# A change to a kernel

A Trainium2 kernel in raw Bass. Each change is traced through the code before it is run; then its result is given, and at the end why.

## The inputs

From the reference program:

~~~python
kernel_name = 'mk_flamingo_gated_d2_seqx_r8_1cd242'
~~~

The reference program's inputs, by name, type and shape:

~~~text
x: float32 [32, 128, 128]
ctx_1024: float32 [32, 77, 128]
g_xattn: float32 [2]
g_ffn: float32 [2]
L0_xattn_wq: float32 [128, 1024]
L0_xattn_wk: float32 [128, 1024]
L0_xattn_wv: float32 [128, 1024]
L0_xattn_wo: float32 [1024, 128]
L0_xattn_bo: float32 [128]
L0_xattn_w1: float32 [128, 512]
L0_xattn_b1: float32 [512]
L0_xattn_w2: float32 [512, 128]
L0_xattn_b2: float32 [128]
L0_xattn_ln1_g: float32 [128]
L0_xattn_ln1_b: float32 [128]
L0_xattn_ln2_g: float32 [128]
L0_xattn_ln2_b: float32 [128]
L0_ffn_gate_w: float32 [64, 128]
L0_ffn_gate_bias: float32 [64]
L0_ffn_Wg: float32 [64, 88, 128]
L0_ffn_Wu: float32 [64, 88, 128]
L0_ffn_Wd: float32 [64, 128, 88]
L0_ffn_Sg: float32 [176, 128]
L0_ffn_Su: float32 [176, 128]
L0_ffn_Sd: float32 [128, 176]
L1_xattn_Wq: float32 [32, 128]
L1_xattn_bq: float32 [32]
L1_xattn_Wk: float32 [32, 128]
L1_xattn_bk: float32 [32]
L1_xattn_Wv: float32 [128, 128]
L1_xattn_bv: float32 [128]
L1_ffn_scale: float32 [128]
L1_ffn_gate_w: float32 [16, 128]
L1_ffn_gate_b: float32 [16]
L1_ffn_mlp1_w: float32 [16, 256, 128]
L1_ffn_mlp1_b: float32 [16, 256]
L1_ffn_mlp2_w: float32 [16, 128, 128]
L1_ffn_mlp2_b: float32 [16, 128]
~~~

## The kernel

This version passes the check below. Parts that the changes do not touch are left out, as marked.

~~~python
import math
from contextlib import ExitStack
import numpy as np
import concourse.bass as bass
from concourse import mybir
F32 = mybir.dt.float32
BF16 = mybir.dt.bfloat16
I32 = mybir.dt.int32
U32 = mybir.dt.uint32
ALU = mybir.AluOpType
ACT = mybir.ActivationFunctionType
AX_X = mybir.AxisListType.X
P = 128
D = 128
B = 32
NC_CTX = 77
H, DH = 16, 64
INNER = H * DH
MLP = 512
E, NG, EI = 64, 8, 88
TOPK, TOPG = 8, 4
E1, K1 = 16, 4
QK = 32
EPS = 1e-5
CHUNKS = 2
TC = B // CHUNKS
G = 4
GC = TC // G
SLOTS = TC * P * TOPK // P + E
SS = SLOTS // G
ROW = D + E
BIG = 65536.0
GONE = -1e30
LIMIT, ALPHA = 7.0, 1.702
V_LN1G, V_LN1B, V_LN2G, V_LN2B, V_B1, V_SCALE, V_BM1 = 0, 1, 2, 3, 4, 8, 9
V_BQ, V_BK, V_GATES, V_END = 25, 26, 27, 31
R_LN1G, R_LN1B, R_BO, R_B2, R_BV, R_GBIAS, R_GB1, R_END = 0, 128, 256, 384, 512, 640, 704, 720
C_ID, C_UP, C_STEP, C_SLOT, C_HOT = 0, 128, 256, 272, 274
class Steps:
    def __init__(self, sem, eng):
        self.sem, self.eng, self.base, self.k = sem, eng, 0, 0
    def done(self, ins):
        ins.then_inc(self.sem, 1)
        self.k += 1
    def wait(self):
        self.eng.wait_ge(self.sem, self.base + self.k)
    def step(self, ins):
        self.done(ins)
        self.wait()
    def loop(self, lo, hi, body, per):
        start = self.base + self.k
        with self.eng.Fori(lo, hi) as i:
            self.base, self.k = (i - lo) * per + start, 0
            body(i)
            assert self.k == per, self.k
        self.base, self.k = start + (hi - lo) * per, 0
def build(nc, a):
    one = lambda i: bass.ds(i, 1)
    ctx = ExitStack()
    with ctx:
        def sb(name, shape, dt=F32):
            return ctx.enter_context(nc.sbuf_tensor("sb_" + name, shape, dt))
        def sem(name):
            return ctx.enter_context(nc.semaphore(name))
        X = sb("X", [P, B, D])
        Yf = sb("Y", [P, B * D])
        Y = Yf[:, :].rearrange("p (b d) -> p b d", b=B)
        XR = sb("XR", [P, TC, ROW])
        WGU = sb("WGU", [P, E, 2 * EI])
        RW_ = sb("RW", [P, E * D])
        WD = RW_[0:EI, :].rearrange("p (e d) -> p e d", e=E)
        CTX = RW_[0:NC_CTX, 0:B * D].rearrange("p (b d) -> p b d", b=B)
        WVT = RW_[0:DH, B * D:B * D + H * D].rearrange("p (h d) -> p h d", h=H)
        WO = RW_[0:DH, B * D + H * D:B * D + 2 * H * D].rearrange("p (h d) -> p h d", h=H)
        AW = sb("AW", [P, 4096])
        WQ, WK = AW[:, 0:1024], AW[:, 1024:2048]
        WH = AW[:, 2048:4096].rearrange("p (h d) -> p h d", h=H)
# ... lines 78 to 81 left out
        VEC = sb("VEC", [P, V_END])
        ROWS = sb("ROWS", [P, R_END])
        CON = sb("CON", [P, C_HOT])
        TG = sb("TG", [P, 4])
        GWT = sb("GWT", [P, E])
        SGW = sb("SGW", [P, 4, EI])
        SDW = sb("SDW", [EI, 2, D])
        UPB = sb("UPB", [P, P], BF16)
        ONB = sb("ONB", [P, P], BF16)
        SELB = sb("SELB", [P, TC, E], BF16)
        CSB = sb("CSB", [P, TC, E], BF16)
        POS = sb("POS", [P, B * TOPK], U32)
        TE = sb("TE", [P, CHUNKS, 2], I32)
        TER = sb("TER", [1, CHUNKS * SLOTS], I32)
        ZT = sb("ZT", [P, G * D])
        BS = sb("BS", [P, TC, 6])
        BSC = sb("BSC", [P, TC, 6])
        ST = sb("ST", [P, 7, TC])
        BSX = sb("BSX", [P, TC, 6])
        STX = sb("STX", [P, 3, TC])
        STC = sb("STC", [NC_CTX, 2, TC])
        N2 = sb("N2", [P, 2 * H])
        RN = sb("RN", [P, 2 * H])
        NT = sb("NT", [P, 4, E])
        PAUSE = sb("PAUSE", [P, 1])
        PS = ctx.enter_context(nc.psum_tensor("PS", [P, 8, 512], F32))
        ID = CON[:, C_ID:C_ID + P]
        SQQ, SQK, QN, KN, QT, PB, GB = (A1[:, 1024 * i:1024 * (i + 1)] for i in range(7))
        ZC, VN = RT5[0:NC_CTX, 1024:1024 + D], RT5[0:NC_CTX, 1152:1152 + D]
        QNT, KNT = RT5[:, 1280:1280 + D], RT5[:, 1408:1408 + NC_CTX]
        ZERO = RT5[:, 0:ROW]
        HT = A1[:, 0:2048].rearrange("p (c n) -> p c n", c=4)
        XT = A1[:, 2048:2560]
        TMP = A1[:, 2560:3072]
        SIL = A1[0:EI, 3072:4096].rearrange("p (c n) -> p c n", c=2)
        SHH = A1[0:EI, 4096:5120].rearrange("p (c n) -> p c n", c=2)
        RS, RC, RA, RB, RK = (RT5[:, 1024 * i:1024 * (i + 1)] for i in range(5))
        XB = [A1[:, 768 * i:768 * (i + 1)].rearrange("p (t n) -> p t n", t=G) for i in range(4)]
        EXT = A1[:, 3072:3584]
        ESI = A1[:, 3584:3584 + G * EI].rearrange("p (t n) -> p t n", t=G)
        EH = A1[:, 4096:4096 + G * EI].rearrange("p (t n) -> p t n", t=G)
        EHT = [A1[0:EI, 4608 + 512 * i:5120 + 512 * i] for i in range(2)]
        YB = [A1[:, 5632 + 512 * i:6144 + 512 * i].rearrange("p (t n) -> p t n", t=G) for i in range(2)]
        W1E = RT5[:, 0:2048].rearrange("p (e n) -> p e n", e=E1)
        W2E = RT5[:, 2048:4096].rearrange("p (e n) -> p e n", e=E1)
        LW = RT5[:, 4096:5120]
        WQT, WKT, WVT1, GW1 = LW[:, 0:32], LW[:, 32:64], LW[:, 64:192], LW[:, 192:208]
        B2S = LW[0:48, 208:336]
        HOT = XR[:, :, :].rearrange("p t n -> p (t n)")[:, 0:E1 * P // 2].bitcast(BF16)
        HOTF = AW[:, 0:2048]
        GBUF = [Yf[:, 1024 * i:1024 * (i + 1)] for i in range(4)]
        CG = AW[0:NC_CTX, 0:512].rearrange("p (t n) -> p t n", t=G)
        CT = AW[:, 512:512 + G * NC_CTX]
        KP = AW[0:QK, 1024:1024 + G * NC_CTX]
        VP = AW[0:NC_CTX, 1536:2048].rearrange("p (t n) -> p t n", t=G)
        QP = AW[0:QK, 2048:2560]
        ZS = AW[0:NC_CTX, 2560:3072]
        HM = [A1[:, 512 * i:512 * (i + 1)] for i in range(2)]
        SG = [A1[:, 1024 + 512 * i:1536 + 512 * i] for i in range(2)]
        XTL = A1[:, 2048:2560]
        SX = [A1[:, 3072 + 512 * i:3584 + 512 * i] for i in range(2)]
        AT = A1[:, 4096:4608]
        RED = A1[:, 6656:6656 + D]
        LB = WGU[:, :, :].rearrange("p e n -> p (e n)")
        TT, ZB = LB[:, 0:2048], LB[:, 2048:4096]
        RTF = LB[0:48, 4096:6144]
        RTB = LB[:, 6144:7168].bitcast(BF16)
        GL, GO = (LB[:, 7168 + 320 * i:7488 + 320 * i].rearrange("p (t e) -> p t e", t=TC) for i in range(2))
        GM8 = LB[:, 7808:7936].rearrange("p (t e) -> p t e", t=TC)
        GD, GSA, GSB, GSEL = (LB[:, 7936 + 256 * i:8192 + 256 * i] for i in range(4))
        R48 = LB[:, 8960:9728].rearrange("p (t j e) -> p t j e", t=TC, j=3)
        HIB = LB[:, 9728:9856].bitcast(BF16).rearrange("p (t e) -> p t e", t=TC)
        GSUM = LB[:, 9856:9856 + TC]
        xs = [nc.dram_tensor(f"sorted_rows{c}", [SLOTS * P, ROW], F32).ap() for c in range(CHUNKS)]
        ys = [nc.dram_tensor(f"sorted_out{c}", [SLOTS * P, D], F32).ap() for c in range(CHUNKS)]
        te_d = nc.dram_tensor("slot_experts", [CHUNKS, SLOTS], I32).ap()
# ... lines 158 to 175 left out
        e_ld = [sem(f"ex_load{i}") for i in range(4)]
        e_t, e_te, e_gu, e_si, e_h, e_ht, e_hte, e_y, e_ye = (sem("ex_" + n) for n in (
            "xT", "xT_out", "gu", "silu", "h", "hT", "hT_out", "y", "y_out"))
        e_st = [sem(f"ex_store{i}") for i in range(2)]
        l_g = [sem(f"l2_gather{i}") for i in range(4)]
# ... lines 181 to 189 left out
        def bank(n, k=1, p0=0, p1=P):
            return PS[p0:p1, n:n + k, :].rearrange("p a n -> p (a n)")
        gu_bank = [PS[:, 1 + 2 * u:3 + 2 * u, :].rearrange("p a (c n) -> p (a c) n", c=2) for u in range(2)]
        def chunk_tiles(c):
            return c * TC, (c + 1) * TC
        def slot_experts(eng, c, i):
            return nc.values_load_multi_w_load_instructions(
                TER[0:1, bass.ds(i * G + c * SLOTS, G)], engines=[eng.engine], min_val=0, max_val=E - 1,
                skip_runtime_bounds_check_because="the table holds the lesser of a count and E - 1")[1]
        NGR = B // G
        def t3(x, n=G):
            return x.rearrange("p (t e) -> p t e", t=n)
        def layer2_act(act):
            def attention(c):
                lo, hi = c * GC, (c + 1) * GC
                def projections(g):
                    act.wait_ge(n_t, g + 1)
                    nc.scalar.activation(XTL, bank(0), ACT.Copy).then_inc(n_te, 1)
                    act.wait_ge(n_ct, g + 1)
                    nc.scalar.activation(CT, bank(1)[:, 0:G * NC_CTX], ACT.Copy).then_inc(n_cte, 1)
                    act.wait_ge(n_q, g + 1)
                    nc.scalar.activation(QP, bank(2, 1, 0, QK), ACT.Identity,
                                         bias=VEC[0:QK, V_BQ:V_BQ + 1]).then_inc(n_qe, 1)
                    act.wait_ge(n_kv, g + 1)
                    nc.scalar.activation(KP, bank(3, 1, 0, QK)[:, 0:G * NC_CTX], ACT.Identity,
                                         bias=VEC[0:QK, V_BK:V_BK + 1]).then_inc(n_kpe, 1)
                def scores(g):
                    act.wait_ge(n_s, g + 1)
                    nc.scalar.activation(ZS, bank(5, 1, 0, NC_CTX), ACT.Tanh,
                                         scale=0.5 / math.sqrt(QK)).then_inc(n_se, 1)
# ... lines 220 to 224 left out
            def route(c):
                for i in range(GC):
                    act.wait_ge(n_t2, c * GC + i + 1)
                    nc.scalar.activation(TT[:, i * 512:(i + 1) * 512], bank(i), ACT.Identity,
                                         scale=VEC[:, V_SCALE:V_SCALE + 1]).then_inc(n_t2e, 1)
                act.wait_ge(n_d, c + 1)
                nc.scalar.activation(GSA, GD, ACT.Silu)
                nc.scalar.activation(GSB, GD, ACT.Silu, scale=-1.0).then_inc(n_de, 1)
                for i in range(GC):
                    act.wait_ge(n_rt, c * GC + i + 1)
                    nc.scalar.activation(RTF[:, i * 512:(i + 1) * 512], bank(i, 1, 0, 48), ACT.Copy)
                    nc.scalar.activation(RTB[0:48, i * 512:(i + 1) * 512], bank(i, 1, 0, 48), ACT.Copy).then_inc(n_rte, 1)
            def experts(c):
                lo, hi = c * GC, (c + 1) * GC
                def sums(g):
                    act.wait_ge(l_y, g * E1 + (E1 + 2))
                    nc.scalar.activation(AT, PS[:, one(g % 2 + 4), :].rearrange("p a n -> p (a n)"),
                                         ACT.Copy).then_inc(n_acce, 1)
                def group(g, first=False):
                    for e in range(E1):
                        act.wait_ge(l_hm, g * E1 + (e + 3))
                        act.wait_ge(l_sx, g * E1 + (e + 1))
                        nc.scalar.activation(SG[e % 2], HM[e % 2], ACT.Silu, scale=ALPHA).then_inc(l_sg, 1)
                        if e == 1 and not first:
                            sums(g - 1)
                group(lo, True)
# ... lines 251 to 258 left out
        def layer2_dve(dve, S, bn, tile_stats, add_rows, add_to_x):
# ... lines 260 to 264 left out
                def z(g):
                    for t in range(G):
                        i = (g - lo) * G + t
                        ins = v.tensor_scalar(ZT[:, t * D:(t + 1) * D], X[:, g * G + t, :], mean[:, one(i)],
                                              rstd[:, one(i)], ALU.subtract, ALU.mult)
                    ins.then_inc(n_z, 1)
                def values(g):
                    dve.wait_ge(n_kv, g + 1)
                    v.tensor_tensor(VP, bank(4, 1, 0, NC_CTX).rearrange("p (t n) -> p t n", t=G),
                                    ROWS[0:NC_CTX, R_BV:R_BV + D].unsqueeze(1).to_broadcast([NC_CTX, G, D]),
                                    ALU.add).then_inc(n_vpe, 1)
                def sigmoid(g):
                    dve.wait_ge(n_se, g + 1)
                    v.tensor_scalar(ZS, ZS, 0.5, 0.5, ALU.mult, ALU.add).then_inc(n_sh, 1)
                def x(g):
                    dve.wait_ge(n_o, g + 1)
                    tiles = bass.ds(g * G, G)
                    v.scalar_tensor_tensor(X[:, tiles, :], t3(bank(6)), TG[:, 2:3], X[:, tiles, :], ALU.mult,
                                           ALU.add).then_inc(n_x, 1)
                    dve.wait_ge(n_x, g + 1)
                    bn(X, BS, ([(g - lo) * G + t for t in range(G)], [g * G + t for t in range(G)]))
# ... lines 286 to 289 left out
                def body(g):
                    sigmoid(g)
                    dve.wait_ge(n_t, g + 2)
                    z(g + 2)
                    x(g)
                    values(g + 1)
# ... lines 296 to 305 left out
                def z(g):
                    for t in range(G):
                        i = (g - lo) * G + t
                        ins = v.tensor_scalar(t3(ZB, TC)[:, i, :], X[:, g * G + t, :], mean[:, one(i)],
                                              both[:, one(i)], ALU.subtract, ALU.mult)
                    ins.then_inc(n_z2, 1)
# ... lines 312 to 350 left out
            def experts(c):
                lo, hi = c * GC, (c + 1) * GC
                def x(g):
                    dve.wait_ge(n_f, g + 1)
                    tiles = bass.ds(g * G, G)
                    v.scalar_tensor_tensor(X[:, tiles, :], t3(bank(7)), TG[:, 3:4], X[:, tiles, :], ALU.mult, ALU.add).then_inc(l_fin, 1)
                def group(g, first=False):
                    for e in range(E1 + 2):
# ... lines 359 to 363 left out
                        if e >= 2:
# ... lines 365 to 368 left out
                            v.scalar_tensor_tensor(SX[k % 2], SG[k % 2], (LIMIT + 1.0) / ALPHA, bank(2 + k % 2),
                                                   ALU.mult, ALU.mult).then_inc(l_sx, 1)
                        if e == 5 and not first:
                            x(g - 1)
                        if c + 1 < CHUNKS and e >= 6 and e < 18:
# ... lines 374 to 389 left out
            for i in range(2):
                dve.wait_ge(e_st[i], 16 * (SS // 2) * CHUNKS)
            S.done(v.memset(RTB, 0.0))
            S.done(v.memset(GL[:, :, E1:E1 + 4], GONE))
# ... lines 394 to 397 left out
        def layer2_pe(pe):
            mm = nc.tensor.matmul
            def attention(c):
                lo, hi = c * GC, (c + 1) * GC
                def projections(g, first=False):
# ... lines 403 to 414 left out
                    mm(bank(3, 1, 0, QK)[:, 0:G * NC_CTX], WKT, CT, start=True, stop=True)
                    if not first:
                        pe.wait_ge(n_vpe, g)
                    for t in range(G):
# ... lines 419 to 421 left out
                def scores(g):
                    pe.wait_ge(n_qe, g + 1)
                    pe.wait_ge(n_kpe, g + 1)
                    for t in range(G):
                        ins = mm(PS[0:NC_CTX, 5, t * P:(t + 1) * P], KP[:, t * NC_CTX:(t + 1) * NC_CTX],
                                 QP[:, t * P:(t + 1) * P], start=True, stop=True)
                    ins.then_inc(n_s, 1)
                def out(g):
                    pe.wait_ge(n_sh, g + 1)
                    pe.wait_ge(n_vpe, g + 1)
                    for t in range(G):
                        ins = mm(PS[:, 6, t * D:(t + 1) * D], ZS[:, t * P:(t + 1) * P], VP[:, t, :],
                                 start=True, stop=True)
                    ins.then_inc(n_o, 1)
# ... lines 436 to 459 left out
            def experts(c):
                lo, hi = c * GC, (c + 1) * GC
                def acc(g):
                    return PS[:, one(g % 2 + 4), :].rearrange("p a n -> p (a n)")
                def cols(x, g):
                    return x[:, bass.ds((g - lo) * 512, 512)]
                def sums(g):
                    pe.wait_ge(n_acce, g + 1)
                    for t in range(G):
                        ins = nc.tensor.transpose(PS[:, 7, t * P:(t + 1) * P], AT[:, t * P:(t + 1) * P], ID)
                    ins.then_inc(n_f, 1)
                def group(g, first=False):
                    for e in range(E1 + 3):
# ... lines 473 to 482 left out
                        if e >= 3:
                            k = e - 3
                            pe.wait_ge(l_sx, g * E1 + (k + 3))
                            mm(acc(g), W2E[:, k, :], SX[k % 2], start=False, stop=(k == E1 - 1)).then_inc(l_y, 1)
                        if e == 2 and not first:
                            sums(g - 1)
                pe.wait_ge(n_rte, hi)
# ... lines 490 to 501 left out
        def _(sp):
# ... lines 503 to 526 left out
            def rows_of(t, step):
                return t[bass.ds(step * (G * P), G * P), :].rearrange("(p t) n -> p t n", p=P)
            for c in range(CHUNKS):
                o = c * SS
                for i in range(2):
                    sp.wait_ge(p_sc[i], 16 * TOPK * (TC // 2) * (c + 1))
                def load(i, r):
                    sp.dma_start(XB[r][:, :, :], rows_of(xs[c], i)).then_inc(e_ld[r], 16)
                def store(i, r):
                    sp.wait_ge(e_ye, o + i + 1)
                    sp.dma_start(rows_of(ys[c], i), YB[r % 2][:, :, :]).then_inc(e_st[r % 2], 16)
                if c == 0:
                    sp.wait_ge(r_x, B // G)
                for i in range(4):
                    if c:
                        sp.wait_ge(e_h, o - 4 + i + 2)
                    load(i, i)
                with sp.Fori(0, SS // 4 - 1) as q:
                    for r in range(4):
                        sp.wait_ge(e_h, q * 4 + (o + r + 2))
                        load(q * 4 + (r + 4), r)
                        store(q * 4 + r, r)
                for r in range(4):
                    store(SS - 4 + r, r)
            sp.wait_ge(l_dve, 1)
            sp.dma_start(CG[:, :, :], a["ctx"][:, 0:G, :]).then_inc(l_cg, 16)
# ... lines 553 to 562 left out
        def _(pool):
            def rows(c):
                if c:
                    for i in range(2):
                        pool.wait_ge(p_sc[i], 16 * TOPK * (TC // 2) * c)
                with pool.Fori(c * GC, (c + 1) * GC) as g:
                    pool.wait_ge(r_z, g + 1)
                    dst = XR[:, bass.ds(g * G - c * TC, G), 0:D]
                    nc.gpsimd.tensor_copy(dst, ZT[:, :].rearrange("p (t d) -> p t d", t=G)).then_inc(r_zc, 1)
# ... lines 572 to 589 left out
            def gather(c):
                lo, hi = chunk_tiles(c)
                for i in range(2):
                    pool.wait_ge(e_st[i], 16 * (SS // 2) * (c + 1))
                for b in range(lo, hi):
                    r = b % 4
# ... lines 596 to 608 left out
        def _(act):
            S = Steps(astep, act)
            act.wait_ge(ld_c, 48)
            nc.scalar.activation(TG[:], VEC[:, V_GATES:V_GATES + 4], ACT.Tanh).then_inc(gates, 1)
            for i in range(4):
                act.wait_ge(wh_mm, i + 1)
                nc.scalar.activation(AW[:, 2048 + 512 * i:2560 + 512 * i], bank(1 + i), ACT.Copy).then_inc(wh_ok, 1)
            def attention(c):
                lo, hi = chunk_tiles(c)
                def qk_in(b):
                    act.wait_ge(a_t, b + 1)
                    nc.scalar.activation(QNT, PS[:, 0, 0:P], ACT.Identity,
                                         bias=VEC[:, V_LN1B:V_LN1B + 1], scale=VEC[:, V_LN1G:V_LN1G + 1])
                    nc.scalar.activation(KNT, PS[:, 0, P:P + NC_CTX], ACT.Identity,
                                         bias=VEC[:, V_LN1B:V_LN1B + 1],
                                         scale=VEC[:, V_LN1G:V_LN1G + 1]).then_inc(a_qk, 1)
                def q_sq(b):
                    act.wait_ge(a_q, b + 1)
                    nc.scalar.activation(SQQ, bank(1, 2), ACT.Square).then_inc(a_sq, 1)
                def k_sq(b):
                    act.wait_ge(a_k, b + 1)
                    nc.scalar.activation(SQK[0:NC_CTX, :], bank(3, 2, 0, NC_CTX), ACT.Square).then_inc(a_sq, 1)
                def roots(b, j):
                    act.wait_ge(a_n2, b * 2 + (1 + j))
                    h = slice(j * H, (j + 1) * H)
                    nc.scalar.activation(RN[:, h], N2[:, h], ACT.Sqrt).then_inc(a_rt, 1)
                def out2(ready, done, dst, b):
                    act.wait_ge(ready, b + 1)
                    nc.scalar.activation(dst, bank(5, 2), ACT.Copy).then_inc(done, 1)
                def g_out(b, j):
                    act.wait_ge(a_g, b * 2 + (1 + j))
                    nc.scalar.activation(GB[:, 512 * j:512 * (j + 1)], bank(5 + j), ACT.Copy).then_inc(a_ge, 1)
                qk_in(lo)
                q_sq(lo)
# ... lines 643 to 659 left out
            def mlp(c):
                lo, hi = c * GC, (c + 1) * GC
                def z_out(g):
                    act.wait_ge(m_t, g + 1)
                    nc.scalar.activation(XT, bank(0), ACT.Identity, bias=VEC[:, V_LN2B:V_LN2B + 1],
                                         scale=VEC[:, V_LN2G:V_LN2G + 1]).then_inc(m_te, 1)
                def gelu(g):
                    for n in range(4):
                        act.wait_ge(m_h, g * 4 + (n + 1))
                        nc.scalar.activation(HT[:, n, :], bank(1 + n), ACT.Gelu,
                                             bias=VEC[:, V_B1 + n:V_B1 + n + 1]).then_inc(m_he, 1)
                z_out(lo)
                gelu(lo)
                with act.Fori(lo, hi - 1) as g:
                    z_out(g + 1)
                    gelu(g + 1)
            def route(c):
                lo, hi = c * GC, (c + 1) * GC
                def z_out(g):
                    act.wait_ge(r_t, g + 1)
                    nc.scalar.activation(XT, bank(0), ACT.Copy).then_inc(r_te, 1)
                def silus(g):
                    for n in range(2):
                        act.wait_ge(r_gu, g * 2 + (n + 1))
                        nc.scalar.activation(SIL[:, n, :], bank(1 + 2 * n, 1, 0, EI), ACT.Silu).then_inc(r_si, 1)
                z_out(lo)
                silus(lo)
                with act.Fori(lo, hi - 1) as g:
                    z_out(g + 1)
                    silus(g + 1)
                act.wait_ge(r_le, (c + 1) * GC)
                nc.scalar.activation(RS, RS, ACT.Sigmoid).then_inc(t_s, 1)
                act.wait_ge(t_rank, c + 1)
                nc.scalar.activation(RA, bank(5, 2), ACT.Copy)
                nc.scalar.activation(NT[:, 1, :], bank(7)[:, 0:E], ACT.Copy).then_inc(t_rout, 1)
            def experts(c):
                o = c * SS
                def x_out(i):
                    act.wait_ge(e_t, o + i + 1)
                    nc.scalar.activation(EXT, bank(0), ACT.Copy).then_inc(e_te, 1)
                def silu(i, u):
                    act.wait_ge(e_gu, o + i + 1)
                    act.wait_ge(e_h, o + i + 1)
                    nc.scalar.activation(ESI, gu_bank[u][:, :, 0:EI], ACT.Silu).then_inc(e_si, 1)
                def y_out(i, u, first=False):
                    act.wait_ge(e_y, o + i + 1)
                    if not first:
                        act.wait_ge(e_st[u], i * 8 + (16 * (o // 2) - 8 * u))
                    nc.scalar.activation(YB[u][:, :, :].rearrange("p t n -> p (t n)"), bank(6 + u),
                                         ACT.Copy).then_inc(e_ye, 1)
                x_out(0)
                silu(0, 0)
                x_out(1)
                silu(1, 1)
                x_out(2)
                def body(i, r, first=False):
                    x_out(i + 2)
                    silu(i + 1, (r + 1) % 2)
                    y_out(i - 1, (r - 1) % 2, first)
                body(1, 1, c == 0)
                body(2, 2, c == 0)
                if c == 0:
                    act.wait_ge(t_rw, CHUNKS)
                    for dst, name in ((W1E, "w1e"), (W2E, "w2e"), (WQT, "wqT1"), (WKT, "wkT1"), (WVT1, "wvT1"),
                                      (GW1, "gw1"), (B2S, "b2s")):
                        act.dma_start(dst, a[name]).then_inc(ld_l, 16)
                    act.dma_start(HOTF, a["hot"]).then_inc(ld_hot, 16)
                with act.Fori(0, (SS - 8) // 4) as q:
                    for r in range(4):
                        body(q * 4 + (3 + r), 3 + r)
                i = 3 + (SS - 8)
                while i + 2 < SS:
                    body(i, i % 4)
                    i += 1
                silu(SS - 1, 1)
                y_out(SS - 3, 1)
                y_out(SS - 2, 0)
                y_out(SS - 1, 1)
            for c in range(CHUNKS):
                attention(c)
                mlp(c)
                route(c)
            for c in range(CHUNKS):
                experts(c)
            layer2_act(act)
        @block.vector
        def _(dve):
            v = nc.vector
            S = Steps(dstep, dve)
            v.memset(ZERO, 0.0)
            S.done(v.memset(N2[:], 1.0))
            S.done(v.memset(ONB[:], 1.0))
            S.done(v.memset(NT[:, 3, :], 1.0))
            dve.wait_ge(ld_c, 48)
            v.tensor_copy(UPB[:], CON[:, C_UP:C_UP + P]).then_inc(cbf, 1)
            dve.sem_inc(a_y, 1)
            dve.sem_inc(m_x, 1)
            dve.wait_ge(ld_x[0], 32)
            dve.wait_ge(gates, 1)
            def rsqrt(dst, src, tmp):
                S.step(v.tensor_scalar(tmp.bitcast(I32), src.bitcast(I32), 1, None, ALU.logical_shift_right))
                S.step(v.tensor_scalar(dst.bitcast(I32), tmp.bitcast(I32), -1, 0x5F3759DF, ALU.mult, ALU.add))
                for _ in range(3):
                    S.step(v.scalar_tensor_tensor(tmp, dst, -0.5, dst, ALU.mult, ALU.mult))
                    S.step(v.tensor_tensor(tmp, tmp, src, ALU.mult))
                    S.step(v.scalar_tensor_tensor(dst, tmp, 1.5, dst, ALU.add, ALU.mult))
            def norms(stats, mean, inv, work, twice=False):
                f = lambda k: stats[:, :, k]
                n = 2 if twice else 1
                w, t = work[:, 0:2], work[:, 2:4]
                S.done(v.tensor_tensor(mean, f(1), f(4), ALU.add))
                S.done(v.tensor_tensor(t[:, 0], f(1), f(4), ALU.subtract))
                S.step(v.tensor_tensor(w[:, 1], f(2), f(5), ALU.add))
                S.done(v.tensor_scalar(mean, mean, 0.5, None, ALU.mult))
                S.step(v.scalar_tensor_tensor(t[:, 0], t[:, 0], 0.25, t[:, 0], ALU.mult, ALU.mult))
                S.step(v.scalar_tensor_tensor(w[:, 1], w[:, 1], 1.0 / D, t[:, 0], ALU.mult, ALU.add))
                S.step(v.tensor_scalar(w[:, 0], w[:, 1], EPS, None, ALU.add))
                if twice:
                    S.step(v.scalar_tensor_tensor(w[:, 1], w[:, 0], EPS, w[:, 1], ALU.mult, ALU.add))
                rsqrt(inv[:, 0:n], w[:, 0:n], t[:, 0:n])
            def bn(src, dst, places):
                v.memset(PAUSE[:], 0.0)
                for i, j in zip(*places):
                    ins = v.bn_stats(dst[:, i, :], src[:, j, :])
                S.done(ins)
            mean, rstd = ST[:, 0, :], ST[:, 1, :]
            k = slice(0, NC_CTX)
            def tile_stats(tiles, rms=False):
                S.wait()
                norms(BS[:, tiles, :], mean[:, tiles], ST[:, 1:3, tiles], ST[:, 3:7, tiles], rms)
            def first_stats():
                def four(q):
                    for j in range(G):
                        v.bn_stats(BSX[:, q * G + j, :], X[:, q * G + j, :])
                        ins = v.bn_stats(BSC[k, q * G + j, :], CTX[:, q * G + j, :])
                    S.done(ins)
                S.loop(0, TC // G, four, 1)
            def attention_stats():
                S.wait()
                norms(BSX, STX[:, 0, :], STX[:, 1:3, :], ST[:, 3:7, :], True)
                norms(BSC[k], STC[:, 0, :], STC[:, 1:2, :], ST[k, 3:7, :])
            def attention(c):
# ... lines 802 to 804 left out
                def z(b):
                    i = b - lo
                    v.tensor_scalar(ZT[:, 0:D], X[:, b, :], meanx[:, one(i)], bothx[:, one(i)], ALU.subtract, ALU.mult)
                    v.tensor_scalar(ZC, CTX[:, b, :], meanc[:, one(i)], rstdc[:, one(i)],
                                    ALU.subtract, ALU.mult).then_inc(a_z, 1)
                def next_z(b):
                    dve.wait_ge(a_t, b)
                    z(b)
                def next_stats(b):
                    v.bn_stats(BSX[:, b - lo, :], X[:, b + TC, :])
                    S.done(v.bn_stats(BSC[k, b - lo, :], CTX[:, b + TC, :]))
                def residual(b):
                    i = b - lo
                    S.step(v.tensor_scalar(Y[:, b, :], X[:, b, :], meanx[:, one(i)], rstdx[:, one(i)],
                                           ALU.subtract, ALU.mult))
                    S.done(v.tensor_tensor(Y[:, b, :], Y[:, b, :], ROWS[:, R_BO:R_BO + D], ALU.add))
                def vn(b):
                    i = b - lo
                    S.step(v.tensor_scalar(VN, CTX[:, b, :], meanc[:, one(i)], rstdc[:, one(i)],
                                           ALU.subtract, ALU.mult))
                    S.step(v.tensor_tensor(VN, VN, ROWS[k, R_LN1G:R_LN1G + D], ALU.mult))
                    v.tensor_tensor(VN, VN, ROWS[k, R_LN1B:R_LN1B + D], ALU.add).then_inc(a_vn, 1)
                def normalise(b, j, n, squares, src, dst, done):
                    h = slice(j * H, (j + 1) * H)
                    dve.wait_ge(a_sq, b * 2 + (1 + j))
                    v.tensor_reduce(N2[0:n, h], squares.rearrange("p (h d) -> p h d", h=H), AX_X,
                                    ALU.add).then_inc(a_n2, 1)
                    dve.wait_ge(a_rt, b * 2 + (1 + j))
                    S.step(v.tensor_scalar(RN[0:n, h], RN[0:n, h], 1e-12, None, ALU.max))
                    S.step(v.reciprocal(RN[0:n, h], RN[0:n, h]))
                    v.tensor_tensor(dst.rearrange("p (h d) -> p h d", h=H), src.rearrange("p (h d) -> p h d", h=H),
                                    RN[0:n, h].unsqueeze(2).to_broadcast([n, H, DH]), ALU.mult).then_inc(done, 1)
                def queries(b):
                    normalise(b, 0, P, SQQ, bank(1, 2), QN, a_qn)
                def keys(b):
                    normalise(b, 1, NC_CTX, SQK[k, :], bank(3, 2, 0, NC_CTX), KN[k, :], a_kn)
                def y(b):
                    dve.wait_ge(a_o, b + 1)
                    v.tensor_tensor(Y[:, b, :], bank(7)[:, 0:D], Y[:, b, :], ALU.add).then_inc(a_y, 1)
                    dve.wait_ge(a_y, b + 2)
                    bn(Y, BS, ([b - lo], [b]))
# ... lines 846 to 854 left out
                def body(b, last=False):
                    if not last:
                        next_z(b + 2)
                    if c + 1 < CHUNKS:
                        next_stats(b)
                    residual(b)
                    queries(b + 1)
                    dve.wait_ge(a_p, b + 1)
                    vn(b + 1)
                    keys(b + 1)
                    if last:
                        residual(b + 1)
                        if c:
                            dve.wait_ge(r_z, c * GC)
                        tile_stats(slice(0, TC - 2))
                    y(b)
# ... lines 871 to 879 left out
                def z(g):
                    for t in range(G):
                        i = (g - lo) * G + t
                        ins = v.tensor_scalar(ZT[:, t * D:(t + 1) * D], Y[:, g * G + t, :], mean[:, one(i)],
                                              rstd[:, one(i)], ALU.subtract, ALU.mult)
                    ins.then_inc(m_z, 1)
                def x(g):
                    dve.wait_ge(m_o, g + 1)
                    tiles = bass.ds(g * G, G)
                    tmp = TMP.rearrange("p (t d) -> p t d", t=G)
                    S.step(v.tensor_tensor(tmp, bank(5).rearrange("p (t d) -> p t d", t=G), Y[:, tiles, :], ALU.add))
                    S.step(v.tensor_tensor(tmp, tmp, ROWS[:, R_B2:R_B2 + D].unsqueeze(1).to_broadcast([P, G, D]),
                                           ALU.add))
                    v.scalar_tensor_tensor(X[:, tiles, :], tmp, TG[:, 0:1], X[:, tiles, :], ALU.mult,
                                           ALU.add).then_inc(m_x, 1)
                    dve.wait_ge(m_x, g + 2)
                    bn(X, BS, ([(g - lo) * G + t for t in range(G)], [g * G + t for t in range(G)]))
# ... lines 897 to 902 left out
                def body(g):
                    dve.wait_ge(m_t, g + 2)
                    z(g + 2)
                    x(g)
# ... lines 907 to 911 left out
            def route(c):
# ... lines 913 to 918 left out
                def z(g):
                    for t in range(G):
                        i = (g - lo) * G + t
                        ins = v.tensor_scalar(ZT[:, t * D:(t + 1) * D], X[:, g * G + t, :], mean[:, one(i)],
                                              rstd[:, one(i)], ALU.subtract, ALU.mult)
                    ins.then_inc(r_z, 1)
                def rest(g):
                    dve.wait_ge(r_l, g + 1)
                    v.tensor_copy(RS.rearrange("p (g n) -> p g n", g=GC)[:, g - lo, :], bank(7)[:, 0:G * E],
                                  ).then_inc(r_le, 1)
                    for n in range(2):
                        dve.wait_ge(r_si, g * 2 + (n + 1))
                        v.tensor_tensor(SHH[:, n, :], SIL[:, n, :], bank(2 + 2 * n, 1, 0, EI), ALU.mult).then_inc(r_h, 1)
                    dve.wait_ge(r_o, g + 1)
                    v.scalar_tensor_tensor(X[:, bass.ds(g * G, G), :], bank(5).rearrange("p (t d) -> p t d", t=G),
                                           TG[:, 1:2], X[:, bass.ds(g * G, G), :], ALU.mult, ALU.add).then_inc(r_x, 1)
# ... lines 935 to 944 left out
            def choose(c):
                t3 = lambda x, n=TC: x.rearrange("p (t e) -> p t e", t=n)
                C = t3(RC)
# ... lines 948 to 951 left out
                N = TC * NG
# ... lines 953 to 983 left out
                A = t3(RA)
# ... lines 985 to 1000 left out
            def weights():
                S.step(v.tensor_copy(t16(RB), SELB[:, :, :]))
                S.step(v.tensor_tensor(RS, RS, RB, ALU.mult))
                sm = RK[:, 512:512 + TC]
                S.step(v.tensor_reduce(sm, t16(RS), AX_X, ALU.add))
                S.step(v.tensor_scalar(sm, sm, 1e-20, None, ALU.add))
                S.step(v.reciprocal(sm, sm))
                S.step(v.tensor_scalar(sm, sm, 2.5, None, ALU.mult))
                S.done(v.tensor_tensor(XR[:, :, D:ROW], t16(RS), sm.unsqueeze(2).to_broadcast([P, TC, E]), ALU.mult))
# ... lines 1010 to 1022 left out
                for j in range(2):
                    w = RS[0:n, 64 * j:64 * j + 64]
                    S.done(v.tensor_scalar(w, end[0:n], CON[0:n, C_SLOT + j:C_SLOT + j + 1], None, ALU.is_le))
                S.wait()
                S.step(v.tensor_reduce(NT[0:n, 0, 0:2], RS[0:n, 0:128].rearrange("p (j e) -> p j e", j=2), AX_X, ALU.add))
                v.tensor_scalar(TE[0:n, c, :], NT[0:n, 0, 0:2], E - 1.0, None, ALU.min).then_inc(t_te, 1)
            def positions(c):
                base = NT[:, 2, :]
                m8 = t16(RK[:, 0:TC * 8])
                S.step(v.tensor_tensor(t16(RA), t16(RA),
                                       base.unsqueeze(1).to_broadcast([P, TC, E]), ALU.add))
                S.step(v.tensor_scalar(RA, RA, -1.0, BIG, ALU.mult, ALU.add))
                S.step(v.tensor_tensor(RA, RA, RB, ALU.mult))
                for t in range(TC):
                    ins = v.max(m8[:, t, :], t16(RA)[:, t, :])
                S.step(ins)
                pos = POS[:, c * TC * TOPK:(c + 1) * TC * TOPK]
                slot, r4 = (RS[:, 128 * i:128 * (i + 1)].bitcast(U32) for i in range(2))
                S.step(v.tensor_scalar(pos, RK[:, 0:TC * 8], -1.0, BIG, ALU.mult, ALU.add))
                S.done(v.tensor_scalar(slot, pos, 7, G - 1, ALU.logical_shift_right, ALU.bitwise_and))
                S.step(v.tensor_scalar(r4, pos, P - 1, 2, ALU.bitwise_and, ALU.logical_shift_left))
                S.step(v.tensor_tensor(slot, slot, r4, ALU.bitwise_or))
                S.step(v.tensor_scalar(pos, pos, 9, 9, ALU.logical_shift_right, ALU.logical_shift_left))
                v.tensor_tensor(pos, pos, slot, ALU.bitwise_or).then_inc(t_rw, 1)
                dve.wait_ge(t_rw, c + 1)
            def add_rows(b, r):
                dve.wait_ge(l_g[r], (b - r) * (4 * TOPK) + 16 * TOPK)
                S.done(v.tensor_reduce(RED, GBUF[r].rearrange("p (k d) -> p d k", k=TOPK), AX_X, ALU.add))
            def add_to_x(b, lo):
                S.wait()
                v.scalar_tensor_tensor(X[:, b, :], RED, TG[:, 1:2], X[:, b, :], ALU.mult, ALU.add).then_inc(l_red, 1)
                dve.wait_ge(l_red, b + 1)
                bn(X, BS, ([b - lo], [b]))
            def experts(c):
                o = c * SS
                dve.wait_ge(t_ter, 16 * (c + 1))
                def h(i, r):
                    e = slot_experts(dve, c, i)
                    dve.wait_ge(e_si, o + i + 1)
                    dve.wait_ge(e_ht, o + i + 1)
                    for t in range(G):
                        ins = v.scalar_tensor_tensor(EH[:, t, :], ESI[:, t, :], XB[r][:, t, one(e[t] + D)],
                                                     gu_bank[r % 2][:, t, EI:2 * EI], ALU.mult, ALU.mult)
                    ins.then_inc(e_h, 1)
                def hT_out(i, r):
                    dve.wait_ge(e_ht, o + i + 2)
                    v.tensor_copy(EHT[r % 2], bank(5, 1, 0, EI)).then_inc(e_hte, 1)
                h(0, 0)
                def body(i, r):
                    hT_out(i, r)
                    h(i + 1, (r + 1) % 4)
                done = 0
                if not c:
                    last = CHUNKS - 1
                    done = 4
                    body(0, 0)
                    weights()
                    body(1, 1)
                    slots(last)
                    body(2, 2)
                    positions(last)
                    body(3, 3)
                else:
                    done = GC * 8
                    start = (c - 1) * TC
                    def steps8(q):
                        for r in range(8):
                            body(q * 8 + r, r % 4)
                            b = q * 4 + (start + r // 2)
                            if r % 2:
                                add_to_x(b, start)
                            else:
                                add_rows(b, r // 2)
                    S.loop(0, GC, steps8, 8)
                with dve.Fori(done // 4, SS // 4 - 1) as q:
                    for r in range(4):
                        body(q * 4 + r, r)
                if c:
                    tile_stats(slice(0, TC))
                for i in range(SS - 4, SS - 1):
                    body(i, i % 4)
                hT_out(SS - 1, 3)
            first_stats()
            attention_stats()
            for c in range(CHUNKS):
                attention(c)
                mlp(c)
                route(c)
            dve.sem_inc(e_h, 1)
            for c in range(CHUNKS):
                experts(c)
            layer2_dve(dve, S, bn, tile_stats, add_rows, add_to_x)
        @block.tensor
        def _(pe):
            mm = nc.tensor.matmul
            pe.wait_ge(ld_c, 48)
            pe.wait_ge(ld_w, 64)
            for i in range(4):
                for j in range(4):
                    h = 4 * i + j
                    ins = mm(PS[:, 1 + i, j * D:(j + 1) * D], WVT[:, h, :], WO[:, h, :], start=True, stop=True)
                ins.then_inc(wh_mm, 1)
            pe.wait_ge(wh_ok, 4)
            def attention(c):
                lo, hi = chunk_tiles(c)
                def T(b):
                    pe.wait_ge(a_z, b + 1)
                    nc.tensor.transpose(PS[:, 0, 0:P], ZT[:, 0:D], ID)
                    nc.tensor.transpose(PS[:, 0, P:P + NC_CTX], ZC, ID[0:NC_CTX, 0:NC_CTX]).then_inc(a_t, 1)
                def q(b):
                    pe.wait_ge(a_qk, b + 1)
                    for j in range(2):
                        ins = mm(PS[:, 1 + j, :], QNT, WQ[:, 512 * j:512 * (j + 1)], start=True, stop=True)
                    ins.then_inc(a_q, 1)
                def k(b):
                    for j in range(2):
                        ins = mm(PS[0:NC_CTX, 3 + j, :], KNT, WK[:, 512 * j:512 * (j + 1)], start=True, stop=True)
                    ins.then_inc(a_k, 1)
                def qT(b):
                    pe.wait_ge(a_qn, b + 1)
                    for j in range(8):
                        ins = nc.tensor.transpose(bank(5, 2)[:, j * P:(j + 1) * P], QN[:, j * P:(j + 1) * P], ID)
                    ins.then_inc(a_qt, 1)
                def p(b):
                    pe.wait_ge(a_qte, b + 1)
                    pe.wait_ge(a_kn, b + 1)
                    pe.wait_ge(a_vn, b + 1)
                    for j in range(2):
                        ins = mm(PS[:, 5 + j, :], VN, KN[0:NC_CTX, 512 * j:512 * (j + 1)], start=True, stop=True)
                    ins.then_inc(a_p, 1)
                def g(b):
                    pe.wait_ge(a_pe, b + 1)
                    for h in range(H):
                        r = DH * (h % 2)
                        ins = mm(PS[r:r + DH, 5 + h // 8, (h // 2 % 4) * D:(h // 2 % 4 + 1) * D],
                                 PB[:, h * DH:(h + 1) * DH], WH[:, h, :], start=True, stop=True)
                        if h % 8 == 7:
                            ins.then_inc(a_g, 1)
                def o(b):
                    pe.wait_ge(a_y, b + 1)
                    for j in range(8):
                        if j % 4 == 0:
                            pe.wait_ge(a_ge, b * 2 + (1 + j // 4))
                        ins = mm(PS[:, 7, 0:D], QT[:, j * P:(j + 1) * P], GB[:, j * D:(j + 1) * D],
                                 start=(j == 0), stop=(j == 7))
                    ins.then_inc(a_o, 1)
# ... lines 1169 to 1183 left out
            def transposes(ready, done, g):
                pe.wait_ge(ready, g + 1)
                for t in range(G):
                    ins = nc.tensor.transpose(PS[:, 0, t * P:(t + 1) * P], ZT[:, t * D:(t + 1) * D], ID)
                ins.then_inc(done, 1)
            def mlp(c):
                lo, hi = c * GC, (c + 1) * GC
                def up(g):
                    pe.wait_ge(m_te, g + 1)
                    for n in range(4):
                        mm(bank(1 + n), W1[:, n * P:(n + 1) * P], XT, start=True, stop=True).then_inc(m_h, 1)
                def down(g):
                    pe.wait_ge(m_x, g + 1)
                    pe.wait_ge(m_he, g * 4 + 4)
                    for t in range(G):
                        for n in range(4):
                            ins = mm(PS[:, 5, t * D:(t + 1) * D], HT[:, n, t * P:(t + 1) * P],
                                     W2[:, n * D:(n + 1) * D], start=(n == 0), stop=(n == 3))
                    ins.then_inc(m_o, 1)
# ... lines 1203 to 1209 left out
            def route(c):
                lo, hi = c * GC, (c + 1) * GC
                def rest(g):
                    pe.wait_ge(r_te, g + 1)
                    for n in range(4):
                        ins = mm(bank(1 + n, 1, 0, EI), SGW[:, n, :], XT, start=True, stop=True)
                        if n % 2:
                            ins.then_inc(r_gu, 1)
                    for t in range(G):
                        ins = mm(PS[:, 7, t * E:(t + 1) * E], XT[:, t * P:(t + 1) * P], GWT[:], start=True, stop=True)
                    ins.then_inc(r_l, 1)
                def down(g):
                    pe.wait_ge(r_h, g * 2 + 2)
                    for t in range(G):
                        for n in range(2):
                            ins = mm(PS[:, 5, t * D:(t + 1) * D], SHH[:, n, t * P:(t + 1) * P], SDW[:, n, :],
                                     start=(n == 0), stop=(n == 1))
                    ins.then_inc(r_o, 1)
                transposes(r_z, r_t, lo)
                rest(lo)
                with pe.Fori(lo, hi - 1) as g:
                    transposes(r_z, r_t, g + 1)
                    down(g)
                    rest(g + 1)
                down(hi - 1)
                pe.wait_ge(t_sel, 2 * c + 2)
                flat = lambda x: x[:, :, :].rearrange("p t e -> p (t e)")
                for j in range(2):
                    mm(PS[:, 5 + j, :], UPB[:], flat(SELB)[:, 512 * j:512 * (j + 1)], start=True, stop=False)
                    mm(PS[:, 5 + j, :], ONB[:], flat(CSB)[:, 512 * j:512 * (j + 1)], start=False, stop=True)
                mm(PS[:, 7, 0:E], ONB[:], SELB[:, TC - 1, :], start=True, stop=False)
                mm(PS[:, 7, 0:E], ONB[:], CSB[:, TC - 1, :], start=False, stop=True).then_inc(t_rank, 1)
                pe.wait_ge(t_rout, c + 1)
            def experts(c):
                o = c * SS
                pe.wait_ge(t_ter, 16 * (c + 1))
                def T(i, r):
                    pe.wait_ge(e_ld[r], i * 4 + (4 * o + 16 - 4 * r))
                    for t in range(G):
                        ins = nc.tensor.transpose(PS[:, 0, t * P:(t + 1) * P], XB[r][:, t, 0:D], ID)
                    ins.then_inc(e_t, 1)
                def gu(i, r):
                    e = slot_experts(pe, c, i)
                    pe.wait_ge(e_te, o + i + 1)
                    for t in range(G):
                        ins = mm(gu_bank[r % 2][:, t, 0:2 * EI], EXT[:, t * P:(t + 1) * P], WGU[:, e[t], :],
                                 start=True, stop=True)
                    ins.then_inc(e_gu, 1)
                def hT(i):
                    pe.wait_ge(e_h, o + i + 2)
                    for t in range(G):
                        ins = nc.tensor.transpose(PS[0:EI, 5, t * P:(t + 1) * P], EH[:, t, :], ID)
                    ins.then_inc(e_ht, 1)
                def down(i, u):
                    e = slot_experts(pe, c, i)
                    pe.wait_ge(e_hte, o + i + 1)
                    if not isinstance(i, int) or i + o >= 2:
                        pe.wait_ge(e_ye, o + i - 1)
                    for t in range(G):
                        ins = mm(PS[:, 6 + u, t * D:(t + 1) * D], EHT[u][:, t * P:(t + 1) * P], WD[:, e[t], :],
                                 start=True, stop=True)
                    ins.then_inc(e_y, 1)
                T(0, 0)
                gu(0, 0)
                T(1, 1)
                gu(1, 1)
                hT(0)
                T(2, 2)
                def body(i, r):
                    gu(i + 1, (r + 1) % 4)
                    T(i + 2, (r + 2) % 4)
                    hT(i)
                    down(i - 1, (r - 1) % 2)
                body(1, 1)
                body(2, 2)
                with pe.Fori(0, (SS - 8) // 4) as q:
                    for r in range(4):
                        body(q * 4 + (3 + r), (3 + r) % 4)
                i = 3 + (SS - 8)
                while i + 2 < SS:
                    body(i, i % 4)
                    i += 1
                gu(SS - 1, 3)
                hT(SS - 2)
                down(SS - 3, 1)
                hT(SS - 1)
                down(SS - 2, 0)
                down(SS - 1, 1)
            for c in range(CHUNKS):
                if c == 0:
                    pass
                attention(c)
                if c == 0:
                    pe.wait_ge(ld_m, 32)
                mlp(c)
# ... lines 1305 to 1308 left out
            pe.wait_ge(ld_wd, 16)
            pe.sem_inc(e_ht, 1)
            for c in range(CHUNKS):
                experts(c)
            layer2_pe(pe)
_OUT = "out"
def kernel(**inputs):
# ... lines 1316 to 1321 left out
    def padded(v):
        out = np.zeros((P, 1), np.float32)
        out[:v.size, 0] = v
        return out
# ... lines 1326 to 1335 left out
    arrays = {
# ... lines 1337 to 1346 left out
        "wd": t(i["L0_ffn_Wd"].transpose(2, 0, 1)),
        "sgu": t(np.stack([i["L0_ffn_Sg"][:EI], i["L0_ffn_Su"][:EI], i["L0_ffn_Sg"][EI:], i["L0_ffn_Su"][EI:]])
                 .transpose(2, 0, 1)),
        "sd": t(i["L0_ffn_Sd"].reshape(D, 2, EI).transpose(2, 1, 0)),
        "wqT1": t(i["L1_xattn_Wq"].T),
        "wkT1": t(i["L1_xattn_Wk"].T),
# ... lines 1353 to 1368 left out
    a = {k: nc.dram_tensor("in_" + k, v.shape, mybir.dt.from_np(v.dtype), kind="ExternalInput").ap()
         for k, v in arrays.items()}
    a[_OUT] = nc.dram_tensor(_OUT, (P, B, D), F32, kind="ExternalOutput").ap()
# ... lines 1372 to 1375 left out
~~~

## The check

Each version is built for the chip and then run in the instruction-level simulator with its race detector on. The run must end, and the outputs must be finite and agree with the reference within bounds. A version can fail by a data race, a semaphore race, a deadlock, NaN or inf, wrong values, a read of memory that it has not written, or a refusal by the build. The simulator fills memory that was never written with NaN and refuses most reads of bytes that still belong to an earlier tile.

## Change 1, to the kernel above

~~~diff
--- before.py
+++ after.py
@@ -701,6 +701,9 @@
                     act.wait_ge(e_gu, o + i + 1)
                     act.wait_ge(e_h, o + i + 1)
                     nc.scalar.activation(ESI, gu_bank[u][:, :, 0:EI], ACT.Silu).then_inc(e_si, 1)
+                def hT_out(i, u):
+                    act.wait_ge(e_ht, o + i + 2)
+                    nc.scalar.activation(EHT[u], bank(5, 1, 0, EI), ACT.Copy).then_inc(e_hte, 1)
                 def y_out(i, u, first=False):
                     act.wait_ge(e_y, o + i + 1)
                     if not first:
@@ -712,9 +715,11 @@
                 x_out(1)
                 silu(1, 1)
                 x_out(2)
+                hT_out(0, 0)
                 def body(i, r, first=False):
                     x_out(i + 2)
                     silu(i + 1, (r + 1) % 2)
+                    hT_out(i, r % 2)
                     y_out(i - 1, (r - 1) % 2, first)
                 body(1, 1, c == 0)
                 body(2, 2, c == 0)
@@ -732,7 +737,9 @@
                     body(i, i % 4)
                     i += 1
                 silu(SS - 1, 1)
+                hT_out(SS - 2, 0)
                 y_out(SS - 3, 1)
+                hT_out(SS - 1, 1)
                 y_out(SS - 2, 0)
                 y_out(SS - 1, 1)
             for c in range(CHUNKS):
@@ -1064,12 +1071,8 @@
                         ins = v.scalar_tensor_tensor(EH[:, t, :], ESI[:, t, :], XB[r][:, t, one(e[t] + D)],
                                                      gu_bank[r % 2][:, t, EI:2 * EI], ALU.mult, ALU.mult)
                     ins.then_inc(e_h, 1)
-                def hT_out(i, r):
-                    dve.wait_ge(e_ht, o + i + 2)
-                    v.tensor_copy(EHT[r % 2], bank(5, 1, 0, EI)).then_inc(e_hte, 1)
                 h(0, 0)
                 def body(i, r):
-                    hT_out(i, r)
                     h(i + 1, (r + 1) % 4)
                 done = 0
                 if not c:
@@ -1101,7 +1104,6 @@
                     tile_stats(slice(0, TC))
                 for i in range(SS - 4, SS - 1):
                     body(i, i % 4)
-                hT_out(SS - 1, 3)
             first_stats()
             attention_stats()
             for c in range(CHUNKS):
~~~

### Trace

1. Hunks in order.
   - ACT `experts` gains `hT_out(i, u)`: waits `e_ht`, reads bank 5, writes `EHT[u]`, increments `e_hte`.
   - ACT calls `hT_out(0, 0)` after `x_out(2)`, and `hT_out(i, r % 2)` in `body` between `silu(i + 1)` and `y_out(i - 1)`.
   - The ACT tail gains `hT_out(SS - 2, 0)` and `hT_out(SS - 1, 1)`.
   - DVE loses its `hT_out`, the call at the head of its `body`, and the last call `hT_out(SS - 1, 3)`.

2. Legality and parity. SLOTS = 16*128*8/128 + 64 = 192 and SS = 48. The ACT source is PSUM partitions 0–87, 512 fp32, and the destination is SBUF `A1[0:EI, ...]`. ScalarE may read PSUM and write SBUF. The Fori passes `3 + r`, so i = 3 gives u = 1 and i = 4 gives u = 0. The tail uses 46 → 0 and 47 → 1. `down(i - 1, (r - 1) % 2)` reads the matching half.

3. Counts. Per chunk ACT calls i = 0, then 1, 2, then 3..42 in the Fori, 43..45 in the while loop, then 46 and 47. That is 48 increments of `e_hte`, as before. `down(i)` waits `o + i + 1`, which is met by the call for i.

4. Does anything wait in a cycle? At the head, PE runs T(0), gu(0), T(1), gu(1), hT(0), T(2). `x_out(2)` needs T(2), and `hT_out(0)` needs `e_ht` >= 2, which is the initial `pe.sem_inc(e_ht, 1)` plus hT(0). At a middle trip i = 20, ACT runs x_out(22), silu(21), hT_out(20), y_out(19). hT(20) needs h(20), which needs silu(20) from the previous ACT trip and hT(19). y_out(19) needs down(19), which needs hT_out(19), also from the previous trip. In the tail, hT_out(46) precedes y_out(45), and PE issues hT(46) before down(45). No cycle appears.

5. Is `EHT[u]` overwritten while PE reads it? hT_out(i) waits for hT(i). PE issues down(i-2) in the body before hT(i), and the Trainium skill's TensorE page says MATMULs start and complete in program order. The wait `act.wait_ge(e_ht, o + i + 2)` therefore covers the last reader.

6. What did the removed DVE call order besides its own copy? Bank 5 is one buffer: `PS[0:EI, 5, ...]` is written by every hT. Formerly DVE ran hT_out(i) and then h(i + 1). PE's hT(i + 1) waits `pe.wait_ge(e_h, o + i + 3)`, met by h(i + 1) (with the initial `dve.sem_inc(e_h, 1)`), and so came behind the copy on DVE's FIFO queue. That route is gone, because the copy now sits on ACT.

7. Is there another route from ACT's hT_out(i) to PE's hT(i + 1)? With o = 0 and i = 0, between hT(0) and hT(1), its own waits included, PE has these waits:
   - gu(2) waits `e_te` >= 3, met by x_out(2), which stands before hT_out(0) on ACT.
   - T(2) and T(3) wait for `e_ld[2]` and `e_ld[3]`, loads with no link to `e_hte`.
   - hT(1) waits `e_h` >= 3, met by h(1). h(1) waits `e_si` >= 2, met by silu(1), also before hT_out(0), and `e_ht` >= 2, met by hT(0) itself.

   The first `e_hte` wait, in down(0), is issued after hT(1). Nothing orders the pair.

8. Middle trip i = 20. Before hT(21), PE has passed down(19), needing `e_hte` >= 20, which is hT_out(19), one short. gu(22) needs x_out(22), ahead of hT_out(20). h(21) needs silu(21), also ahead of it. T(23) needs load(23), which SP issues after store(18), hence after y_out(18), an earlier ACT trip. Last trip: hT(47) follows down(45), which needs hT_out(45). hT_out(46) stays open.

9. Can they overlap in time? After hT(i), ACT copies 512 columns while DVE runs four 88-column operations and then releases PE. The copy may often finish first, yet no semaphore guarantees it. The PSUM page warns that a TensorE write and a ScalarE read on one bank × quadrant raise a collision, with wrong data read. Here they share bank 5 and the very same bytes.

10. Remaining places. ESI is still guarded by silu's `e_h` wait, and EH by h's `e_ht` wait. The `S.loop(0, GC, steps8, 8)` count is unaffected, because hT_out never touched S. The end of layer 1 is still gated by `e_st`, which follows y_out. Left-out parts of layer 2 are not needed here.

11. Weighing. Values and progress look sound on a favourable schedule. The unordered pair, ACT's read of bank 5 in hT_out(i) against PE's write in hT(i + 1), exists from i = 0 and at every trip. The forecast is that the race detector reports it first, as a data race in PSUM.

Verdict before the run: it fails with a data race (chance of passing: 5 in 100).

### Result

The version failed with a data race.

~~~text
PsumBankConflict: PSUM bank conflict (core 0): PE WRITE(PS) and the earlier Activation READ(PS) both use PSUM bank 5, partitions 0-31, and nothing orders them: the earlier instruction is Activation instruction #401 and engine PE is only synchronized with Activation instructions through #400.
Prior Instruction I-2283 : ACT Activation wait:S[ex_hT]>=2 out=[dt.float32@sb_A1_set+4608:[[7168, 88], [1, 512]]] in=[dt.float32@PS_set+2560:[[4096, 88], [1, 512]], 0, 1, 0] func=ActivationFunctionType.Copy  update:S[ex_hT_out]++1
Current Instruction I-8818 :  PE Matmult wait:S[ex_h]>=3 out=[dt.float32@PS_set+2560:[[4096, 88], [1, 128]]] in=[dt.float32@sb_CON_set:[[274, 128], [1, 128]], dt.float32@sb_A1_set+4096:[[7168, 128], [1, 88]]] start_tensor_calc=True stop_tensor_calc=True is_transpose=True tile_size=(128, 128) tile_position=(0, 0) 
~~~

## Trying a fix

Step 7 found this pair. The message's wait `ex_hT` >= 2 marks Activation #401 as `hT_out(0, 0)` reading bank 5, and `ex_h` >= 3 marks the PE write as `hT(1)`. PE knows Activation only through #400. `hT(i)` must wait for `hT_out(i - 1)`.

~~~diff
--- before.py
+++ after.py
@@ -1260,4 +1260,6 @@
                 def hT(i):
                     pe.wait_ge(e_h, o + i + 2)
+                    if not isinstance(i, int) or i + o >= 1:
+                        pe.wait_ge(e_hte, o + i)
                     for t in range(G):
                         ins = nc.tensor.transpose(PS[0:EI, 5, t * P:(t + 1) * P], EH[:, t, :], ID)
~~~

The count `o + i` is reached by `hT_out(i - 1)`, so every rewrite of bank 5 follows the ACT read, including the first one of chunk 1 at 48. The risk is a deadlock, but `hT_out(i - 1)` needs only `hT(i - 1)` and ACT work that PE's preceding trip feeds; in the tail `hT_out(46)` precedes `y_out(45)`. The guard skips the empty wait at zero. A hidden conflict in left-out lines is the remaining doubt. Chance of passing: 92 in 100.

The patched version passed the check.

The run confirms that the added wait closes the reported pair without a deadlock, in the simulator; the patched version was not run on a chip. It cures the fault and keeps the copy on ACT. The overlap of that read with the next `hT`, which one buffer cannot allow, is given up. Inside `hT` the wait covers all its calls; the same wait on DVE before `h(i + 1)` would also serve, but would hold DVE back too.

## Why change 1 failed

The Trainium skill's PSUM page decides it: a TensorE write and a ScalarE read of one bank and quadrant must be ordered. Before the change, DVE's queue gave that order, with the copy ahead of the operation that raised `e_h`. On a chip an overlap brings a collision error and wrong data; how often is not known from these runs.

The trace in hindsight. Steps 6 to 8 decided it, and they hold: the order had rested on the removed DVE copy, and the other waits before the next `hT` stop short of ACT's copy. The recount of steps 3 and 8 holds: 48 calls per chunk, and `down(19)` waits for `e_hte` at 20, which `hT_out(19)` gives. The failing run settles that the pair is met as early as i = 0. The patched version's pass agrees with steps 4 and 5 in the simulator, as it reported neither a deadlock nor a race on `EHT`; that settles nothing about the chip. No deciding step leaned on left-out lines.

To carry over. When a copy out of a single PSUM bank moves to another engine, check whether the next write to that bank was held back only by a later instruction on the old engine's queue; if so, the next write must be ordered behind the copy in another way, for instance by a wait on the copy's own semaphore, in the writer or in something that the writer already waits for.
